# Streamed weight-piece sums, piece low parts and down-weight low parts moved from the Vector engine to GpSimd in the Strassen-style expert phase

A Trainium2 kernel in raw Bass, reviewed for correctness before it was run.

## The reference

~~~python
import numpy as np
import jax
import jax.numpy as jnp
def _softmax(x, axis=-1):
    return jax.nn.softmax(x, axis=axis)
def _gelu(x):
    return jax.nn.gelu(x, approximate=True)
def _silu(x):
    return jax.nn.silu(x)
def _sigmoid(x):
    return jax.nn.sigmoid(x)
def _layernorm(x, axis=-1, eps=1e-05):
    m = jnp.mean(x, axis=axis, keepdims=True)
    v = jnp.var(x, axis=axis, keepdims=True)
    return (x - m) / jnp.sqrt(v + eps)
def _scatter_add(tgt, idx, src, axis=0):
    return tgt.at[idx].add(src)
def _segment_sum(src, seg, n):
    return jax.ops.segment_sum(src, seg, n)
kernel_name = 'mk_xattn_ffn_d1_seqx_r4_43d380'
def setup_inputs(seed: int=0):
    np.random.seed(seed)
    _w = jnp.asarray
    def _rec_inputs():
        import jax
        import jax.numpy as jnp
        _rk = jax.random.key(seed)
        x = -7.109e-05 + 0.9999 * jax.random.normal(jax.random.fold_in(_rk, 1), (4, 512, 512), jnp.float32)
        _lenS = 512 - jax.random.randint(jax.random.fold_in(_rk, 7), (4,), 0, max(1, 512 // 4) + 1, jnp.int32)
        _lenS2 = 512 - jax.random.randint(jax.random.fold_in(_rk, 8), (4,), 0, max(1, 512 // 4) + 1, jnp.int32)
        _ctx_512P = jax.random.normal(jax.random.fold_in(_rk, 11), (4, 16, 128), jnp.float32)
        _ctx_512c = jax.random.dirichlet(jax.random.fold_in(_rk, 511), 0.3 * jnp.ones((16,), jnp.float32), (4, 512))
        _ctx_512t = jnp.einsum('bsk,bkd->bsd', _ctx_512c, _ctx_512P)
        _ctx_512t = _ctx_512t * jax.lax.rsqrt(jnp.mean(jnp.square(_ctx_512t)) + 1e-12) * 0.953939
        ctx_512 = 2.81802e-05 + 1.00001 * (_ctx_512t + 0.3 * jax.random.normal(jax.random.fold_in(_rk, 611), (4, 512, 128), jnp.float32))
        return (x, ctx_512)
    x, ctx_512 = _rec_inputs()
    def _L0_xattn_setup():
        import jax, jax.numpy as jnp
        import numpy as np
        EPS = 1e-06
        IMAGE_DIMS = 512
        key = jax.random.key(seed)
        k1, k2, k3 = jax.random.split(key, 3)
        B, I, J, D = (16, 512, 512, 128)
        p = jax.random.normal(k1, (B, I, J), dtype=jnp.float32)
        k_v = jax.random.normal(k2, (B, J, D), dtype=jnp.float32)
        W_k = jax.random.normal(k3, (D, D), dtype=jnp.float32) * (1.0 / np.sqrt(D))
        b_k = jnp.zeros((D,), dtype=jnp.float32)
        ln_gamma = jnp.ones((J,), dtype=jnp.float32)
        ln_beta = jnp.zeros((J,), dtype=jnp.float32)
        return {'p': p, 'k_v': k_v, 'W_k': W_k, 'b_k': b_k, 'ln_gamma': ln_gamma, 'ln_beta': ln_beta}
    _L0_xattn_all = _L0_xattn_setup()
    _L0_xattn_in = {k: v for k, v in _L0_xattn_all.items() if k in ('W_k', 'b_k', 'ln_gamma', 'ln_beta')}
    del _L0_xattn_all
    def _L0_ffn_setup():
        import jax, jax.numpy as jnp
        import numpy as np
        import math
        GOLDEN_CENTER = 1.0 / math.e
        GOLDEN_LOWER = 0.5 - math.log(4.0 / 3.0)
        GOLDEN_UPPER = 0.5
        B, T, D = (4, 256, 512)
        E = 8
        F = 2048 // (E // 2)
        R = 64
        NL = 2
        def _router_weights(x, Wr, temperature):
            logits = jnp.einsum('btd,de->bte', x, Wr)
            inhibition = jax.nn.sigmoid(logits / temperature)
            in_zone = (inhibition >= GOLDEN_LOWER) & (inhibition <= GOLDEN_UPPER)
            distance = jnp.abs(inhibition - GOLDEN_CENTER)
            w = jnp.exp(-distance / 0.1) * in_zone.astype(x.dtype)
            wsum = w.sum(axis=-1, keepdims=True)
            no_expert = wsum < 1e-08
            fb = jnp.exp(-distance / 0.3)
            _, top2 = jax.lax.top_k(fb, 2)
            fb_mask = jax.nn.one_hot(top2, E, dtype=x.dtype).sum(axis=-2)
            fb_w = fb * fb_mask
            fb_w = fb_w / jnp.clip(fb_w.sum(axis=-1, keepdims=True), 1e-08)
            w = jnp.where(no_expert, fb_w, w)
            return w / jnp.clip(w.sum(axis=-1, keepdims=True), 1e-08)
        key = jax.random.key(seed)
        ks = jax.random.split(key, 13)
        s = 0.02
        x = jax.random.normal(ks[0], (B, T, D), dtype=jnp.float32)
        Wg = jax.random.normal(ks[1], (E, D, F), dtype=jnp.float32) * s
        Wu = jax.random.normal(ks[2], (E, D, F), dtype=jnp.float32) * s
        Wd = jax.random.normal(ks[3], (E, F, D), dtype=jnp.float32) * s
        Ga = jax.random.normal(ks[4], (NL, D, R), dtype=jnp.float32) * s
        Gb = jax.random.normal(ks[5], (NL, R, F), dtype=jnp.float32) * s
        Ua = jax.random.normal(ks[6], (NL, D, R), dtype=jnp.float32) * s
        Ub = jax.random.normal(ks[7], (NL, R, F), dtype=jnp.float32) * s
        Da = jax.random.normal(ks[8], (NL, F, R), dtype=jnp.float32) * s
        Db = jax.random.normal(ks[9], (NL, R, D), dtype=jnp.float32) * s
        Wr = jax.random.normal(ks[10], (D, E), dtype=jnp.float32) * s
        temperature = jnp.ones((1,), dtype=jnp.float32)
        return {'x': x, 'Wg': Wg, 'Wu': Wu, 'Wd': Wd, 'Ga': Ga, 'Gb': Gb, 'Ua': Ua, 'Ub': Ub, 'Da': Da, 'Db': Db, 'Wr': Wr, 'temperature': temperature}
    _L0_ffn_all = _L0_ffn_setup()
    _L0_ffn_in = {k: v for k, v in _L0_ffn_all.items() if k in ('Wg', 'Wu', 'Wd', 'Ga', 'Gb', 'Ua', 'Ub', 'Da', 'Db', 'Wr', 'temperature')}
    del _L0_ffn_all
    return {'x': x, 'ctx_512': ctx_512, 'L0_xattn_W_k': _L0_xattn_in['W_k'], 'L0_xattn_b_k': _L0_xattn_in['b_k'], 'L0_xattn_ln_gamma': _L0_xattn_in['ln_gamma'], 'L0_xattn_ln_beta': _L0_xattn_in['ln_beta'], 'L0_ffn_Wg': _L0_ffn_in['Wg'], 'L0_ffn_Wu': _L0_ffn_in['Wu'], 'L0_ffn_Wd': _L0_ffn_in['Wd'], 'L0_ffn_Ga': _L0_ffn_in['Ga'], 'L0_ffn_Gb': _L0_ffn_in['Gb'], 'L0_ffn_Ua': _L0_ffn_in['Ua'], 'L0_ffn_Ub': _L0_ffn_in['Ub'], 'L0_ffn_Da': _L0_ffn_in['Da'], 'L0_ffn_Db': _L0_ffn_in['Db'], 'L0_ffn_Wr': _L0_ffn_in['Wr'], 'L0_ffn_temperature': _L0_ffn_in['temperature']}
def reference(x, ctx_512, L0_xattn_W_k, L0_xattn_b_k, L0_xattn_ln_gamma, L0_xattn_ln_beta, L0_ffn_Wg, L0_ffn_Wu, L0_ffn_Wd, L0_ffn_Ga, L0_ffn_Gb, L0_ffn_Ua, L0_ffn_Ub, L0_ffn_Da, L0_ffn_Db, L0_ffn_Wr, L0_ffn_temperature):
    import jax
    import jax.numpy as jnp
    def _L0_xattn_ref(p, k_v, W_k, b_k, ln_gamma, ln_beta):
        import jax, jax.numpy as jnp
        import numpy as np
        EPS = 1e-06
        IMAGE_DIMS = 512
        kv = k_v @ W_k.T + b_k
        out = jnp.einsum('bij,bjd->bid', p, kv)
        scale = IMAGE_DIMS ** (-0.5)
        sim = jnp.einsum('bid,bjd->bij', out, kv) * scale
        mu = jnp.mean(sim, axis=-1, keepdims=True)
        var = jnp.var(sim, axis=-1, keepdims=True)
        sim = (sim - mu) * jax.lax.rsqrt(var + EPS) * ln_gamma + ln_beta
        attn = jax.nn.softmax(sim, axis=-1)
        return attn
    def _L0_ffn_ref(x, Wg, Wu, Wd, Ga, Gb, Ua, Ub, Da, Db, Wr, temperature):
        import jax, jax.numpy as jnp
        import numpy as np
        import math
        GOLDEN_CENTER = 1.0 / math.e
        GOLDEN_LOWER = 0.5 - math.log(4.0 / 3.0)
        GOLDEN_UPPER = 0.5
        B, T, D = (4, 256, 512)
        E = 8
        F = 2048 // (E // 2)
        R = 64
        NL = 2
        def _router_weights(x, Wr, temperature):
            logits = jnp.einsum('btd,de->bte', x, Wr)
            inhibition = jax.nn.sigmoid(logits / temperature)
            in_zone = (inhibition >= GOLDEN_LOWER) & (inhibition <= GOLDEN_UPPER)
            distance = jnp.abs(inhibition - GOLDEN_CENTER)
            w = jnp.exp(-distance / 0.1) * in_zone.astype(x.dtype)
            wsum = w.sum(axis=-1, keepdims=True)
            no_expert = wsum < 1e-08
            fb = jnp.exp(-distance / 0.3)
            _, top2 = jax.lax.top_k(fb, 2)
            fb_mask = jax.nn.one_hot(top2, E, dtype=x.dtype).sum(axis=-2)
            fb_w = fb * fb_mask
            fb_w = fb_w / jnp.clip(fb_w.sum(axis=-1, keepdims=True), 1e-08)
            w = jnp.where(no_expert, fb_w, w)
            return w / jnp.clip(w.sum(axis=-1, keepdims=True), 1e-08)
        weights = _router_weights(x, Wr, temperature)
        gate = jnp.einsum('btd,edf->ebtf', x, Wg)
        up = jnp.einsum('btd,edf->ebtf', x, Wu)
        gate = gate.at[:NL].add(jnp.einsum('btd,edr,erf->ebtf', x, Ga, Gb))
        up = up.at[:NL].add(jnp.einsum('btd,edr,erf->ebtf', x, Ua, Ub))
        mid = jax.nn.silu(gate) * up
        out = jnp.einsum('ebtf,efd->ebtd', mid, Wd)
        out = out.at[:NL].add(jnp.einsum('ebtf,efr,erd->ebtd', mid[:NL], Da, Db))
        return jnp.einsum('bte,ebtd->btd', weights, out)
    x = x + _L0_xattn_ref(_layernorm(x, axis=-1), ctx_512, L0_xattn_W_k, L0_xattn_b_k, L0_xattn_ln_gamma, L0_xattn_ln_beta)
    x = x + _L0_ffn_ref(_layernorm(x, axis=-1), L0_ffn_Wg, L0_ffn_Wu, L0_ffn_Wd, L0_ffn_Ga, L0_ffn_Gb, L0_ffn_Ua, L0_ffn_Ub, L0_ffn_Da, L0_ffn_Db, L0_ffn_Wr, L0_ffn_temperature)
    return x
_drawn_inputs = setup_inputs
def setup_inputs(seed=0):
    import zlib
    import numpy as np
    out = dict(_drawn_inputs(seed))
    spreads = {'L0_xattn_b_k': (0.0, 0.8),
     'L0_xattn_ln_gamma': (1.0, 0.6),
     'L0_xattn_ln_beta': (0.0, 0.8)}
    factors = {'ctx_512': 8.0,
     'L0_xattn_W_k': 8.0,
     'L0_ffn_Ga': 8.0,
     'L0_ffn_Gb': 8.0,
     'L0_ffn_Ua': 8.0,
     'L0_ffn_Ub': 8.0,
     'L0_ffn_Da': 8.0,
     'L0_ffn_Db': 8.0}
    for name, (base, spread) in spreads.items():
        noise = np.random.default_rng([zlib.crc32(name.encode()), seed]).standard_normal(out[name].shape)
        drawn = base * np.exp(spread * noise) if base else spread * noise
        out[name] = jnp.asarray(drawn.astype(out[name].dtype))
    for name, factor in factors.items():
        out[name] = (out[name] * factor).astype(out[name].dtype)
    return out
~~~

## The kernel before

This version passed the check below.

Parts that the change does not touch are left out, as marked.

~~~python
import math
from contextlib import ExitStack
import concourse.bass as bass
from concourse import mybir
B, S, D = 4, 512, 512
C = 128
E, F, R = 8, 512, 64
P = 128
KT = D // P
FT = F // P
TT = S // P
NBLK = B
LORA_EXPERTS = 2
POSITIONS = E
PLAIN = E - LORA_EXPERTS
PAIRS = ((0, 1), (2, 3))
FIRST_HALF = -1
EARLIER = FT
UNIT_CREDIT = 2
BLOCK_CREDIT = 4
GOLDEN_CENTER = 1.0 / math.e
GOLDEN_LOWER = 0.5 - math.log(4.0 / 3.0)
Z_LOWER = math.log(GOLDEN_LOWER / (1.0 - GOLDEN_LOWER))
Z_UPPER = 2.0 ** -23
SCALE = 512.0 ** -0.5
LN_EPS = 1e-5
SIM_EPS = 1e-6
EPS_OF_VAR = SIM_EPS / SCALE ** 2
ROUTER_STEPS = 14
OUT_BANK = [0, 1]
SIM_BANK = [2, 3, 0, 1]
STEPS = 2 * (POSITIONS - 1)
SWAP = POSITIONS - 1
GATE, UP = 0, 1
BANK_B, BANK_C = 1, 2
COMBO = {1: 2, 2: 3, 3: 7, 4: 1, 5: 4, 6: 5, 7: 6}
C12, C11, C22, C21 = 0, 1, 2, 3
DOWN_ORDER = (0, 2, 1, 3)
LORA_JOBS = ((0, 2), (0, 0), (0, 1), (1, 2), (1, 0), (1, 1))
HALF = S // 2
FIRST, SECOND, WHOLE = slice(0, HALF), slice(HALF, S), slice(0, S)
def xattn_ffn_kernel(nc, x, xT, ctxT, wkT, bk, gamma, beta, wg, wu, wd, loraT, lora, wr, temperature, out):
    fp32 = mybir.dt.float32
    f32r = mybir.dt.float32r
    ALU = mybir.AluOpType
    ACT = mybir.ActivationFunctionType
    AX = mybir.AxisListType
    with ExitStack() as ctx:
        def sb(name, shape, dt=fp32):
            return ctx.enter_context(nc.sbuf_tensor(name, shape, dt))
        def sem(name):
            return ctx.enter_context(nc.semaphore(name))
        arena_at = nc.sbuf_base + (-nc.sbuf_base) % 32
        arena = sb("arena", [P, (32 + 64 + 72 + 16 + 16) * 256])
        KB = 1024
# ... lines 56 to 93 left out
        x_spill = nc.dram_tensor("x_spill", [2, 2, P, KT * S], fp32, kind="Internal").ap()
        x21_spill = nc.dram_tensor("x21_spill", [P, 2 * S], fp32, kind="Internal").ap()
        acc_spill = nc.dram_tensor("acc_spill", [P, 2 * TT * D], fp32, kind="Internal").ap()
        merged = nc.dram_tensor("merged", [LORA_EXPERTS, 3, 512, 512], fp32, kind="Internal").ap()
# ... lines 98 to 125 left out
        rw = sb("rw", [P, B * TT * E])
        def in_raw(first, n):
            return w_raw[:, :, :, :].rearrange("p m k c -> p (m k c)")[:, first * 512:(first + n) * 512]
        x_cols = in_raw(0, 4).rearrange("p (k i) -> p k i", k=4)
# ... lines 130 to 140 left out
        tiles = ctx.enter_context(nc.psum_tensor("tiles", [P, 4, 512], fp32))
        gate_up = ctx.enter_context(nc.psum_tensor("gate_up", [P, 4, 512], fp32))
# ... lines 143 to 236 left out
        def tile_of(a, t):
            return xacc[:, bass.ds((a * TT + t) * D, D)]
        def plain(ap):
            return ap.bitcast(fp32)
        def logitsT_of(a):
# ... lines 242 to 265 left out
        def _(sp):
# ... lines 267 to 269 left out
            def load_piece(j):
                k, m, f = j // 4, j % 4 // 2, j % 2
                source = weights_of(k, m).rearrange("(k p) f -> p k f", p=P)
                for g, cols in ((0, f + 2), (1, f)):
                    sp.dma_start(piece[j % 3][:, 2 * g:2 * g + 2, :].rearrange("p g (k c) -> p (g k) c", k=2),
                                 source[:, :, cols * P:(cols + 1) * P]).then_inc(piece_loaded[j % 3], 16)
            def load_next_piece(j):
                if j < 4 * STEPS:
                    sp.wait_ge(p_mm[4], j - 2)
                    load_piece(j)
            def load_wd(k):
                sp.dma_start(wd_raw[:, :, :], weights_of(k, 2).rearrange("(k p) f -> p k f", p=P)).then_inc(wd_loaded, 16)
            def load_lora(job):
                e, m = LORA_JOBS[job]
# ... lines 284 to 323 left out
            def store_x(a):
                sp.wait_ge(xT_lo_ready, (a + 1) * TT)
                for part, xT_part in enumerate((xT_hi, xT_lo)):
                    sp.dma_start(x_spill[a - 2, part, :, :], plain(xT_part[:, a * KT * S:(a + 1) * KT * S])).then_inc(x_stored, 16)
            def quadrant(b, part, first):
                return x_spill[b, part, :, first * S:(first + 2) * S]
            def load_back(slot, source):
                sp.dma_start(x_back[:, slot, :], source).then_inc(x_back_loaded, 16)
# ... lines 332 to 348 left out
            store_merged(0)
            for k in range(1, STEPS):
                if k < len(LORA_JOBS):
                    sp.wait_ge(merged_stored, 16 * k)
                    load_lora(k)
                if k == SWAP - 1:
                    sp.wait_ge(merged_stored, 16 * len(LORA_JOBS))
                    load_back(0, quadrant(1, 0, 0))
# ... lines 357 to 359 left out
                load_next_piece(4 * k + 2)
                if k == SWAP:
                    sp.wait_ge(d_mm, 8 * k)
                    load_wd(k)
# ... lines 364 to 367 left out
                load_next_piece(4 * k + 3)
                if k == SWAP - 1:
                    sp.wait_ge(sums_made, 6)
                    load_back(1, quadrant(0, 0, 0))
                    load_back(3, quadrant(0, 1, 0))
                    sp.dma_start(x21_spill, x_back[:, 2, :]).then_inc(x21_stored, 16)
                load_next_piece(4 * k + 4)
                if k == SWAP - 1:
                    sp.wait_ge(sums_made, 7)
                    sp.wait_ge(x21_stored, 16)
                    load_back(3, quadrant(1, 0, 2))
                    load_back(2, quadrant(1, 1, 2))
                if k != SWAP:
                    sp.wait_ge(d_mm, 8 * k)
                    load_wd(k)
                if k == SWAP - 1:
                    sp.wait_ge(sums_made, 8)
                    load_back(2, x21_spill)
# ... lines 386 to 388 left out
            for i in range(2 * TT):
                store_out(2 * TT + i, 8 * (STEPS - 1) + i + 1)
            sp.wait_ge(stored, 16 * B * TT)
        @block.gpsimd
        def _(pool):
            nc.gpsimd.memset(ident[:, :], 0.0).then_inc(consts_made, 1)
            nc.gpsimd.memset(below[:, :, :], 1.0).then_inc(consts_made, 1)
            nc.gpsimd.memset(neg_half[:, :], -0.5).then_inc(consts_made, 1)
            nc.gpsimd.memset(fold[:, :], 0.0).then_inc(consts_made, 1)
            pool.wait_ge(consts_made, 4)
            nc.gpsimd.affine_select(out=ident[:, :], in_=ident[:, :], compare_op=ALU.not_equal, fill=1.0,
                                    base=0, pattern=[[-1, P]], channel_multiplier=1).then_inc(masks_made, 1)
            nc.gpsimd.affine_select(out=below[:, :, :], in_=below[:, :, :], compare_op=ALU.is_gt, fill=0.0,
                                    base=0, pattern=[[1, E], [-1, E]], channel_multiplier=0).then_inc(masks_made, 1)
            for i in range(2):
                nc.gpsimd.affine_select(out=fold[:, :], in_=fold[:, :], compare_op=ALU.not_equal, fill=1.0,
                                        base=-i * E, pattern=[[-1, E]], channel_multiplier=1).then_inc(masks_made, 1)
                pool.wait_ge(masks_made, i + 3)
            pool.sem_inc(lo_made, UNIT_CREDIT)
            def inverse_root(a, i):
                pool.wait_ge(var_ready[i], a + 2)
                nc.gpsimd.tensor_tensor(rstd[:, i, :], var[:, i, :], neg_half[:, :], ALU.pow)\
                  .then_inc(rstd_ready[i], 1)
            def half_inverse_root(h, i):
                cols = slice(2 * h, 2 * h + 2)
                pool.wait_ge(var_ready[i], h + 1)
                nc.gpsimd.tensor_tensor(rstd[:, i, cols], var[:, i, cols], neg_half[:, cols], ALU.pow)\
                  .then_inc(rstd_ready[i], 1)
            def low_part(n, f, tokens=WHOLE):
                pool.wait_ge(hi_made, n * FT + f + 1 + EARLIER)
                if tokens == WHOLE:
                    pool.wait_ge(down_mm, n * TT + BLOCK_CREDIT)
                nc.gpsimd.tensor_tensor(mid_lo[:, f, tokens], mid[:, f % 2, tokens], plain(mid_hi[:, f, tokens]),
                                        ALU.subtract).then_inc(lo_made, 1)
            def first_gate_up_low_parts(pieces):
                for f in pieces:
                    cols = slice(f * P, (f + 1) * P)
                    pool.wait_ge(w_hi_made, f + 1)
                    for m in range(2):
                        ins = nc.gpsimd.tensor_tensor(w_lo[:, m, :, cols], first_raw(m)[:, :, cols],
                                                      plain(w_hi[:, m, :, cols]), ALU.subtract)
                    ins.then_inc(w_gu_ready, 1)
            def first_down_low_part(k):
                pool.wait_ge(w_hi_made, 5)
                ins = nc.gpsimd.tensor_tensor(w_lo[:, 2, k, :], first_raw(2)[:, k, :], plain(w_hi[:, 2, k, :]), ALU.subtract)
                if k == FT - 1:
                    ins.then_inc(w_d_ready, 1)
            def load_again(b, first, product):
                pool.wait_ge(p_mm[product], 4 * SWAP)
                cols = slice((b * KT + first) * S, (b * KT + first + 2) * S)
                for part, xT_part in enumerate((xT_hi, xT_lo)):
                    pool.dma_start(xT_part[:, cols], x_spill[b, part, :, first * S:(first + 2) * S].bitcast(f32r)).then_inc(x_again[product], 16)
            half_inverse_root(0, 1)
            half_inverse_root(1, 1)
            first_gate_up_low_parts((0,))
            half_inverse_root(0, 2)
            first_gate_up_low_parts((1, 2, 3))
            for f in range(FT):
                low_part(FIRST_HALF, f, FIRST)
                if f == 0:
                    half_inverse_root(1, 2)
                first_down_low_part(f)
            def first_expert(n, tokens=WHOLE):
                low_part(n, 0, tokens)
                inverse_root(n + 1, 1)
                low_part(n, 1, tokens)
                low_part(n, 2, tokens)
                inverse_root(n + 1, 2)
                low_part(n, 3, tokens)
            first_expert(0, SECOND)
            for n in range(1, B - 1):
                first_expert(n)
            for f in range(FT):
                low_part(B - 1, f)
            pool.wait_ge(x_stored, 64)
            load_again(0, 0, 1)
            load_again(1, 2, 3)
            load_again(0, 2, 2)
        @block.scalar
        def _(act):
            act.dma_start(wkT_sb, wkT).then_inc(wk_loaded, 16)
            act.dma_start(bk_col[:, :], bk.rearrange("(d o) -> d o", o=1)).then_inc(bk_loaded, 16)
            act.wait_ge(consts_made, 4)
            nc.scalar.activation(half_less_center[:, :], neg_half[:, 0:1], ACT.Copy, scale=2 * GOLDEN_CENTER - 1)\
              .then_inc(center_made, 1)
            def split_gate_up(g, f, src):
                cols = slice(f * P, (f + 1) * P)
                for m in range(2):
                    ins = nc.scalar.activation(w_hi[:, m, :, cols], src(m)[:, :, cols], ACT.Copy)
                ins.then_inc(w_hi_made, 1)
            def split_down(src):
                nc.scalar.activation(w_hi[:, 2, :, :], src(2), ACT.Copy).then_inc(w_hi_made, 1)
            def raw(m):
                return w_raw[:, m, :, :]
            def unit(n, f, tokens=WHOLE):
                u = n * FT + f + EARLIER
                act.wait_ge(gu_mm, u + 1)
                act.wait_ge(mid_made, u - 1 + UNIT_CREDIT)
                nc.scalar.activation(silu[:, f % 2, tokens], gate_up[:, 2 * (f % 2), tokens], ACT.Silu)\
                  .then_inc(silu_made, 1)
                act.wait_ge(mid_made, u + 1 + UNIT_CREDIT)
                if tokens == WHOLE:
                    act.wait_ge(down_mm, n * TT + BLOCK_CREDIT)
                nc.scalar.activation(mid_hi[:, f, tokens], mid[:, f % 2, tokens], ACT.Copy).then_inc(hi_made, 1)
            def center_context(a):
                act.wait_ge(ctx_sum_made, a + 1)
                reach(act, kv_mm, 2 * a)
                nc.scalar.activation(ctx_centered, ctxT_sb, ACT.Identity, scale=float(S), bias=neg_ctx_sum[:, 0:1])\
                  .then_inc(ctx_centered_made, 1)
            def copy_kv(a):
                act.wait_ge(kv_mm, 2 * a + 1)
                act.wait_ge(out_mm, 2 * a)
                nc.scalar.activation(kv, gate_up[:, 2, :].rearrange("p (j d) -> p j d", j=4), ACT.Copy, scale=1.0 / S)\
                  .then_inc(kv_ready, 1)
            def copy_kvT(a):
                act.wait_ge(kv_mm, 2 * a + 2)
                reach(act, sim_mm, a * TT)
                nc.scalar.activation(kvT, gate_up[:, 3, :], ACT.Identity, bias=bk_col[:, 0:1]).then_inc(kvT_ready, 1)
            def copy_outT(a, banks):
                for h in range(2):
                    act.wait_ge(out_mm, 2 * a + h + 1)
                    nc.scalar.activation(outT[:, h * HALF:(h + 1) * HALF], banks[:, OUT_BANK[h], 0:HALF], ACT.Copy)\
                      .then_inc(outT_ready, 1)
# ... lines 512 to 587 left out
            def piece_high_part(j):
                if j < 4 * STEPS:
                    act.wait_ge(piece_summed, 4 * j + 4)
                    nc.scalar.activation(piece_hi[j % 3][:, :, :], piece[j % 3][:, 1:8, :], ACT.Copy)\
                       .then_inc(piece_hi_made, 1)
            def wd_high_part(k):
                act.wait_ge(wd_loaded, 16 * k + 16)
                nc.scalar.activation(wd_hi[:, :, :], wd_raw[:, :, :], ACT.Copy).then_inc(wd_hi_made, 1)
            def copy_p1(j):
                act.wait_ge(p_mm[1], j + 1)
# ... lines 598 to 702 left out
        def _(dve):
# ... lines 704 to 707 left out
            def spread(i, mv, a, scale, eps, plus=None):
# ... lines 709 to 714 left out
                nc.vector.scalar_tensor_tensor(var[:, i, :], mv[:, :, 1], scale, var[:, i if plus is None else plus, :],
                                               ALU.mult, ALU.add).then_inc(var_ready[i], 1)
            def normalise(a, t, out_after):
                if t == 0 and out_after:
# ... lines 719 to 721 left out
                nc.vector.tensor_scalar(xn[t], tile_of(a, t), mv3[:, t, 0:1], rstd[:, 2, t:t + 1],
                                        ALU.subtract, ALU.mult).then_inc(xn_ready, 1)
            def x_low_part(a, t, bank):
                dve.wait_ge(xT_hi_ready, a * TT + t + 1)
                cols = slice(t * P, (t + 1) * P)
                nc.vector.tensor_tensor(block_of(xT_lo, a)[:, :, cols], bank.rearrange("p (k i) -> p k i", k=KT),
                                        plain(block_of(xT_hi, a)[:, :, cols]), ALU.subtract).then_inc(xT_lo_ready, 1)
            def half_stats(h, i, mv, scale, eps, source, plus=None):
                pair = slice(2 * h, 2 * h + 2)
# ... lines 731 to 739 left out
                nc.vector.scalar_tensor_tensor(var[:, i, pair], mv[:, pair, 1], scale, var[:, i if plus is None else plus, pair],
                                               ALU.mult, ALU.add).then_inc(var_ready[i], 1)
            def context_sum(a):
                dve.wait_ge(ctx_loaded, 16 * a + 16)
                reach(dve, ctx_centered_made, a)
                nc.vector.tensor_reduce(neg_ctx_sum[:, :], ctxT_sb, AX.X, ALU.add, negate=True).then_inc(ctx_sum_made, 1)
            def x_stats(a):
                first = isinstance(a, int) and a == 0
# ... lines 748 to 766 left out
            def read_scores(ts):
                for t in ts:
                    nc.vector.scalar_tensor_tensor(zt[:, t, :], tiles[:, SIM_BANK[t], :], mv2[:, t, 0:1], gamma_sb[:, :],
                                                   ALU.subtract, ALU.mult).then_inc(sim_read, 1)
            def sim_norm(a, pair, rstd_count=None):
                dve.wait_ge(rstd_ready[1], a + 2 if rstd_count is None else rstd_count)
                for t in pair:
                    dve.wait_ge(sim_read, a * TT + t + 1)
                    nc.vector.scalar_tensor_tensor(zt[:, t, :], zt[:, t, :], rstd[:, 1, t:t + 1], beta_sb[:, :],
                                                   ALU.mult, ALU.add).then_inc(z_ready, 1)
            def row_maxima(a, pair):
                for t in pair:
# ... lines 779 to 781 left out
            def add_attention(a, ts=range(TT)):
                for t in ts:
# ... lines 784 to 786 left out
                    nc.vector.scalar_tensor_tensor(tile_of(a, t), zt[:, t, :], rsum[:, t:t + 1], tile_of(a, t),
                                                   ALU.mult, ALU.add).then_inc(x2_ready, 1)
            def ln2_stats(a):
                dve.wait_ge(x2_ready, a * TT + TT)
# ... lines 791 to 844 left out
            def accumulate(n, b, s):
                for t in range(TT):
                    dve.wait_ge(down_mm, n * TT + t + 1 + BLOCK_CREDIT)
                    nc.vector.scalar_tensor_tensor(tile_of(b, t), tiles[:, t, :],
                                                   rw[:, bass.ds((b * TT + t) * E + s, 1)], tile_of(b, t),
                                                   ALU.mult, ALU.add).then_inc(acc_done, 1)
            def split_gate_up(g, f, src):
                cols = slice(f * P, (f + 1) * P)
# ... lines 853 to 863 left out
            def lora_a_low_part(job):
                dve.wait_ge(lora_hi, 2 * job + 2)
                nc.vector.tensor_tensor(lora_a_split[R:2 * R, :], lora_a[R:2 * R, :], plain(lora_a_split[R:2 * R, :]),
                                        ALU.subtract).then_inc(lora_a_split_done, 1)
            def add_lora(job):
                dve.wait_ge(lora_mm, job + 1)
                for h in range(2):
                    part = lora_w[:, 2 * h:2 * h + 2, :]
                    nc.vector.tensor_tensor(part, part, tiles[:, 2 * h:2 * h + 2, :], ALU.add).then_inc(lora_added, 1)
            def piece_sums(j):
                if j >= 4 * STEPS:
                    return
                w = piece[j % 3]
                a21, a22, a11, a12, s1, s2, s3, s4 = (w[:, i, :] for i in range(8))
                dve.wait_ge(piece_loaded[j % 3], 32 * (j // 3 + 1))
                nc.vector.tensor_tensor(s1, a21, a22, ALU.add).then_inc(piece_summed, 1)
                nc.vector.tensor_tensor(s3, a11, a21, ALU.subtract).then_inc(piece_summed, 1)
                dve.wait_ge(piece_summed, 4 * j + 1)
                nc.vector.tensor_tensor(s2, s1, a11, ALU.subtract).then_inc(piece_summed, 1)
                dve.wait_ge(piece_summed, 4 * j + 3)
                nc.vector.tensor_tensor(s4, a12, s2, ALU.subtract).then_inc(piece_summed, 1)
            def piece_low_part(j):
                if j >= 4 * STEPS:
                    return
                dve.wait_ge(piece_hi_made, j + 1)
                for first, last in ((1, 5), (5, 8)):
                    ins = nc.vector.tensor_tensor(piece_lo[j % 3][:, first:last, :], piece[j % 3][:, first:last, :],
                                                  plain(piece_hi[j % 3][:, first - 1:last - 1, :]), ALU.subtract)
                ins.then_inc(piece_ready, 1)
            def wd_low_part(k):
                dve.wait_ge(wd_hi_made, k + 1)
                for h in range(2):
                    part = slice(2 * h, 2 * h + 2)
                    ins = nc.vector.tensor_tensor(wd_lo[:, part, :], wd_raw[:, part, :], plain(wd_hi[:, part, :]),
                                                  ALU.subtract)
                ins.then_inc(wd_ready, 1)
            def c_target(k, which, m, c):
                if which == GATE:
# ... lines 902 to 930 left out
            def add_down(k, h):
                b, s = 2 * (k // SWAP) + h, 1 + k % SWAP
                for t in range(TT):
                    dve.wait_ge(d_mm, 8 * k + 4 * h + t + 1)
                    nc.vector.scalar_tensor_tensor(tile_of(b, t), tiles[:, t, :],
                                                   rw[:, (b * TT + t) * E + s:(b * TT + t) * E + s + 1], tile_of(b, t),
                                                   ALU.mult, ALU.add).then_inc(d_added, 1)
            def difference(to, left, right):
                nc.vector.tensor_tensor(to, left, right, ALU.subtract).then_inc(t_made, 1)
            def t_low_part(made, to, source, hi):
                dve.wait_ge(t_hi_made, made)
                nc.vector.tensor_tensor(to, source, plain(hi), ALU.subtract).then_inc(x_ready, 1)
            t3 = slice(KT * S, KT * S + 2 * S)
            def x_sum(to, a, first):
                cols = slice((a * KT + first) * S, (a * KT + first + 2) * S)
                nc.vector.tensor_tensor(tx_sum[:, to, :], plain(xT_hi[:, cols]), plain(xT_lo[:, cols]), ALU.add)\
                  .then_inc(sums_made, 1)
            def back_sum(to, other, loaded):
                dve.wait_ge(x_back_loaded, 16 * loaded)
                nc.vector.tensor_tensor(x_back[:, to, :], x_back[:, to, :], x_back[:, other, :], ALU.add).then_inc(sums_made, 1)
            def mid_low_part(k, m, c):
                dve.wait_ge(mids_hi_made, 8 * k + 4 * m + c + 1)
# ... lines 953 to 972 left out
            def scores_of(t):
                return tiles[:, SIM_BANK[t], :]
            def x_of(t):
                return tile_of(0, t)
            dve.wait_ge(var_ready[0], 1)
            half_stats(0, 1, mv2, 1.0, 0.0, scores_of, plus=0)
# ... lines 979 to 1051 left out
            read_logits(B - 1, tiles)
            x_sum(0, 0, 2)
            router(B - 1)
            unit(B - 1, 2)
            dve.wait_ge(sums_made, 4)
            dve.wait_ge(t_made, 3)
            difference(tx_sum[:, 0, :], tx_sum[:, 0, :], tx_sum[:, 2, :])
            piece_sums(0)
            t_low_part(1, tx_lo[:, 1, :], tx_sum[:, 1, :], tx_hi[:, 1, :])
            unit(B - 1, 3)
            t_low_part(3, tx_lo[:, 2, :], tx_sum[:, 2, :], tx_hi[:, 2, :])
            t_low_part(2, xT_lo[:, t3], t3_sum[:, :], xT_hi[:, t3])
            t_low_part(4, tx_lo[:, 0, :], tx_sum[:, 0, :], tx_hi[:, 0, :])
            piece_low_part(0)
            piece_sums(1)
            piece_low_part(1)
            dve.wait_ge(rw_ready, B)
            accumulate(B - 1, B - 1, 0)
            for k in range(STEPS):
                j = 4 * k
                lora = k < len(LORA_JOBS)
                if k > 0:
                    combine(k - 1, UP, 1, C22)
                    make_mid(k - 1, 1, C11)
                    mid_low_part(k - 1, 1, C12)
                    make_mid(k - 1, 1, C22)
                    mid_low_part(k - 1, 1, C11)
                if k == SWAP:
                    dve.wait_ge(x_back_loaded, 16 * 9)
                    dve.wait_ge(t_made, 7)
                    difference(x_back[:, 2, :], x_back[:, 2, :], x_back[:, 3, :])
                    mid_low_part(k - 1, 1, C22)
                    make_mid(k - 1, 1, C21)
                    t_low_part(5, tx_lo[:, 1, :], x_back[:, 1, :], tx_hi[:, 1, :])
                    t_low_part(6, tx_lo[:, 2, :], x_back[:, 3, :], tx_hi[:, 2, :])
                    mid_low_part(k - 1, 1, C21)
                    t_low_part(7, xT_lo[:, t3], x_back[:, 0, :], xT_hi[:, t3])
                    piece_sums(j + 1)
                    t_low_part(8, tx_lo[:, 0, :], x_back[:, 2, :], tx_hi[:, 0, :])
                    piece_low_part(j + 1)
                    add_down(k - 1, 0)
                    add_down(k - 1, 1)
                elif k > 0:
                    mid_low_part(k - 1, 1, C22)
                    make_mid(k - 1, 1, C21)
                    piece_sums(j + 1)
                if k in (0, SWAP):
                    for c in (C12, C11, C22):
                        combine(k, GATE, 0, c)
                    piece_sums(j + 2)
                    piece_low_part(j + 2)
                    combine(k, GATE, 1, C12)
                    combine(k, GATE, 1, C11)
                    wd_low_part(k)
                    combine(k, GATE, 1, C22)
                    piece_sums(j + 3)
                    if lora:
                        lora_a_low_part(k)
                        lora_b_low_part(k)
                    combine(k, UP, 0, C12)
                    piece_low_part(j + 3)
                else:
                    combine(k, GATE, 0, C12)
                    mid_low_part(k - 1, 1, C21)
                    combine(k, GATE, 0, C11)
                    combine(k, GATE, 0, C22)
                    piece_low_part(j + 1)
                    piece_sums(j + 2)
                    piece_low_part(j + 2)
                    if k == SWAP - 1:
                        back_sum(0, 1, 4)
                        back_sum(2, 3, 4)
                    if k == SWAP + 1:
                        dve.wait_ge(acc_loaded, 16)
                    add_down(k - 1, 0)
                    piece_sums(j + 3)
                    combine(k, GATE, 1, C12)
                    combine(k, GATE, 1, C11)
                    piece_low_part(j + 3)
                    combine(k, GATE, 1, C22)
                    if k == SWAP - 1:
                        back_sum(1, 3, 6)
                        dve.wait_ge(sums_made, 7)
                        difference(x_back[:, 1, :], x_back[:, 0, :], x_back[:, 1, :])
                        back_sum(3, 2, 8)
                        dve.wait_ge(sums_made, 8)
                        difference(x_back[:, 0, :], x_back[:, 3, :], x_back[:, 0, :])
                        dve.wait_ge(t_made, 6)
                        difference(x_back[:, 3, :], x_back[:, 3, :], x_back[:, 1, :])
                    add_down(k - 1, 1)
                    if lora:
                        lora_a_low_part(k)
                        lora_b_low_part(k)
                    piece_sums(j + 4)
                    combine(k, UP, 0, C12)
                if k == 0:
                    dve.wait_ge(down_mm, BLOCK_CREDIT + B * TT)
                combine(k, UP, 0, C11)
                make_mid(k, 0, C12)
                combine(k, UP, 0, C22)
                make_mid(k, 0, C11)
                mid_low_part(k, 0, C12)
                make_mid(k, 0, C22)
                mid_low_part(k, 0, C11)
                if k in (0, SWAP):
                    if lora:
                        add_lora(k)
                    mid_low_part(k, 0, C22)
                    piece_sums(j + 4)
                    make_mid(k, 0, C21)
                    piece_low_part(j + 4)
                else:
                    piece_low_part(j + 4)
                    mid_low_part(k, 0, C22)
                    wd_low_part(k)
                    if lora:
                        add_lora(k)
                    make_mid(k, 0, C21)
                combine(k, UP, 1, C12)
                mid_low_part(k, 0, C21)
                combine(k, UP, 1, C11)
                make_mid(k, 1, C12)
            k = STEPS - 1
            combine(k, UP, 1, C22)
            make_mid(k, 1, C11)
            mid_low_part(k, 1, C12)
            make_mid(k, 1, C22)
            mid_low_part(k, 1, C11)
            mid_low_part(k, 1, C22)
            make_mid(k, 1, C21)
            mid_low_part(k, 1, C21)
            add_down(k, 0)
            add_down(k, 1)
        @block.tensor
        def _(pe):
            pe.sem_inc(down_mm, BLOCK_CREDIT)
            def three_passes(dst, w_h, w_l, x_h, x_l, first, last):
                nc.tensor.matmul(dst, w_h, x_h, start=first, stop=False)
                nc.tensor.matmul(dst, w_h, x_l, start=False, stop=False)
                return nc.tensor.matmul(dst, w_l, x_h, start=False, stop=last)
            def project_kv(a):
                pe.wait_ge(ctx_centered_made, a + 1)
                for j in range(4):
                    ins = nc.tensor.matmul(gate_up[:, 2, j * C:(j + 1) * C], ctx_centered[:, j * P:(j + 1) * P], wkT_sb,
                                           start=True, stop=True)
                ins.then_inc(kv_mm, 1)
            def project_kvT(a):
                nc.tensor.matmul(gate_up[:, 3, :], wkT_sb, ctxT_sb, start=True, stop=True).then_inc(kv_mm, 1)
            def transpose_tile(dst, src):
                for k in range(KT):
                    ins = nc.tensor.transpose(dst[:, k * P:(k + 1) * P], src[:, k * P:(k + 1) * P], ident[:, :])
                ins.then_inc(transposed, 1)
            def x_times_kv(a, h, banks):
                pe.wait_ge(xT_loaded, 16 * a + 16)
                pe.wait_ge(kv_ready, a + 1)
                for j in range(4):
                    ins = nc.tensor.matmul(banks[:, OUT_BANK[h], 0:HALF], kv[:, j, :],
                                           x_cols[:, j, h * HALF:(h + 1) * HALF], start=(j == 0), stop=(j == 3))
                ins.then_inc(out_mm, 1)
            def scores(a, t):
# ... lines 1212 to 1231 left out
            def unit(n, b, f, tokens=WHOLE, tiles_made=None):
                pe.wait_ge(mid_made, n * FT + f - 1 + EARLIER + UNIT_CREDIT)
                p = f % 2
                cols = slice(f * P, (f + 1) * P)
                x_hi, x_lo = block_of(xT_hi, b), block_of(xT_lo, b)
                if tiles_made is not None:
                    pe.wait_ge(xT_hi_ready, tiles_made)
                    reach(pe, xT_lo_ready, tiles_made - 2)
                for m in range(2):
                    dst = gate_up[:, 2 * p + m, tokens]
                    for k in range(KT):
                        nc.tensor.matmul(dst, w_hi[:, m, k, cols], x_hi[:, k, tokens], start=(k == 0), stop=False)
                        nc.tensor.matmul(dst, w_lo[:, m, k, cols], x_hi[:, k, tokens], start=False, stop=False)
                if tiles_made is not None:
                    pe.wait_ge(xT_lo_ready, tiles_made)
                for m in range(2):
# ... lines 1248 to 1251 left out
            def down(n, f):
                pe.wait_ge(lo_made, n * FT + f + 1 + EARLIER + UNIT_CREDIT)
                for t in range(TT):
                    if f == 0:
                        pe.wait_ge(acc_done, n * TT + t + 1)
                    toks = slice(t * P, (t + 1) * P)
                    ins = three_passes(tiles[:, t, :], mid_hi[:, f, toks], mid_lo[:, f, toks],
                                       w_hi[:, 2, f, :], w_lo[:, 2, f, :], f == 0, f == FT - 1)
                    if f == FT - 1:
                        ins.then_inc(down_mm, 1)
            def low_rank(job):
# ... lines 1263 to 1268 left out
                for k in range(4):
                    rows = slice(k * P, (k + 1) * P)
                    nc.tensor.matmul(tiles[:, k, :], lora_a_split[:, rows], lora_b_hi[:, :], start=True, stop=False)
                    ins = nc.tensor.matmul(tiles[:, k, :], lora_a_split[:, rows], lora_b_lo[:, :], start=False, stop=True)
                ins.then_inc(lora_mm, 1)
            def product(j, i, dst, first=False, last=False):
                hi, lo = piece_hi[j % 3], piece_lo[j % 3]
                for kt in range(2):
                    cols = slice(kt * P, (kt + 1) * P)
                    w_h, w_l = hi[:, COMBO[i] - 1, cols], lo[:, COMBO[i], cols]
                    x_h, x_l = x_operand(i, kt)
                    nc.tensor.matmul(dst, w_h, x_h, start=first and kt == 0, stop=False, skip_group_check=True)
                    nc.tensor.matmul(dst, w_l, x_h, start=False, stop=False, skip_group_check=True)
                    ins = nc.tensor.matmul(dst, w_h, x_l, start=False, stop=last and kt == 1, skip_group_check=True)
                ins.then_inc(p_mm[i], 1)
            def fourth(j):
                pe.wait_ge(c_made[C22], j + 1)
                product(j, 4, gate_bank(j), last=True)
            def quad(j, pending):
                k = j // 4
                swap = k == SWAP and j % 4 == 0
                start = j == 0
                pe.wait_ge(piece_ready, j + 1)
                if j >= 2:
                    before = j - 2
# ... lines 1294 to 1332 left out
            def down_half(k, h, pending):
                pe.wait_ge(wd_ready, k + 1)
                r = 2 * k + h
                if r == 0:
# ... lines 1337 to 1446 left out
def kernel(**inputs):
# ... lines 1448 to 1469 left out
    for name, value in given.items():
        a = _np.ascontiguousarray(value)
        arrays[f"in_{name}_dram"] = a
        args.append(nc.dram_tensor(f"in_{name}_dram", a.shape, _mybir.dt.from_np(a.dtype), kind="ExternalInput").ap())
    args.append(nc.dram_tensor("out_0_dram", (B, S, D), _mybir.dt.float32, kind="ExternalOutput").ap())
# ... lines 1475 to 1478 left out
~~~

## The change

The Vector engine carries most of the elementwise work of the expert phase. The change gives GpSimd, idle there apart from the reload DMAs, the operand sums of each weight piece, the low parts of the pieces, and the low part of the down weights. The helpers are copied to the GpSimd block with the same waits and increments, in the same order per step. The Vector engine keeps pieces 0 and 1 and the piece after the swap, besides its combines, mids, accumulation and LoRA work.

~~~diff
--- before.py
+++ after.py
@@ -437,8 +437,35 @@
                 pool.wait_ge(p_mm[product], 4 * SWAP)
                 cols = slice((b * KT + first) * S, (b * KT + first + 2) * S)
                 for part, xT_part in enumerate((xT_hi, xT_lo)):
                     pool.dma_start(xT_part[:, cols], x_spill[b, part, :, first * S:(first + 2) * S].bitcast(f32r)).then_inc(x_again[product], 16)
+            def piece_sums(j):
+                if j >= 4 * STEPS:
+                    return
+                w = piece[j % 3]
+                a21, a22, a11, a12, s1, s2, s3, s4 = (w[:, i, :] for i in range(8))
+                pool.wait_ge(piece_loaded[j % 3], 32 * (j // 3 + 1))
+                nc.gpsimd.tensor_tensor(s1, a21, a22, ALU.add).then_inc(piece_summed, 1)
+                nc.gpsimd.tensor_tensor(s3, a11, a21, ALU.subtract).then_inc(piece_summed, 1)
+                pool.wait_ge(piece_summed, 4 * j + 1)
+                nc.gpsimd.tensor_tensor(s2, s1, a11, ALU.subtract).then_inc(piece_summed, 1)
+                pool.wait_ge(piece_summed, 4 * j + 3)
+                nc.gpsimd.tensor_tensor(s4, a12, s2, ALU.subtract).then_inc(piece_summed, 1)
+            def piece_low_part(j):
+                if j >= 4 * STEPS:
+                    return
+                pool.wait_ge(piece_hi_made, j + 1)
+                for first, last in ((1, 5), (5, 8)):
+                    ins = nc.gpsimd.tensor_tensor(piece_lo[j % 3][:, first:last, :], piece[j % 3][:, first:last, :],
+                                                  plain(piece_hi[j % 3][:, first - 1:last - 1, :]), ALU.subtract)
+                ins.then_inc(piece_ready, 1)
+            def wd_low_part(k):
+                pool.wait_ge(wd_hi_made, k + 1)
+                for h in range(2):
+                    part = slice(2 * h, 2 * h + 2)
+                    ins = nc.gpsimd.tensor_tensor(wd_lo[:, part, :], wd_raw[:, part, :], plain(wd_hi[:, part, :]),
+                                                  ALU.subtract)
+                ins.then_inc(wd_ready, 1)
             half_inverse_root(0, 1)
             half_inverse_root(1, 1)
             first_gate_up_low_parts((0,))
             half_inverse_root(0, 2)
@@ -460,11 +487,27 @@
                 first_expert(n)
             for f in range(FT):
                 low_part(B - 1, f)
             pool.wait_ge(x_stored, 64)
-            load_again(0, 0, 1)
-            load_again(1, 2, 3)
-            load_again(0, 2, 2)
+            for k in range(STEPS):
+                j = 4 * k
+                if k == SWAP:
+                    load_again(0, 0, 1)
+                    load_again(1, 2, 3)
+                    load_again(0, 2, 2)
+                if k not in (0, SWAP):
+                    piece_sums(j + 1)
+                    piece_low_part(j + 1)
+                piece_sums(j + 2)
+                piece_low_part(j + 2)
+                if k in (0, SWAP):
+                    wd_low_part(k)
+                piece_sums(j + 3)
+                piece_low_part(j + 3)
+                piece_sums(j + 4)
+                piece_low_part(j + 4)
+                if k not in (0, SWAP):
+                    wd_low_part(k)
         @block.scalar
         def _(act):
             act.dma_start(wkT_sb, wkT).then_inc(wk_loaded, 16)
             act.dma_start(bk_col[:, :], bk.rearrange("(d o) -> d o", o=1)).then_inc(bk_loaded, 16)
@@ -1093,42 +1136,31 @@
                     add_down(k - 1, 1)
                 elif k > 0:
                     mid_low_part(k - 1, 1, C22)
                     make_mid(k - 1, 1, C21)
-                    piece_sums(j + 1)
                 if k in (0, SWAP):
                     for c in (C12, C11, C22):
                         combine(k, GATE, 0, c)
-                    piece_sums(j + 2)
-                    piece_low_part(j + 2)
                     combine(k, GATE, 1, C12)
                     combine(k, GATE, 1, C11)
-                    wd_low_part(k)
                     combine(k, GATE, 1, C22)
-                    piece_sums(j + 3)
                     if lora:
                         lora_a_low_part(k)
                         lora_b_low_part(k)
                     combine(k, UP, 0, C12)
-                    piece_low_part(j + 3)
                 else:
                     combine(k, GATE, 0, C12)
                     mid_low_part(k - 1, 1, C21)
                     combine(k, GATE, 0, C11)
                     combine(k, GATE, 0, C22)
-                    piece_low_part(j + 1)
-                    piece_sums(j + 2)
-                    piece_low_part(j + 2)
                     if k == SWAP - 1:
                         back_sum(0, 1, 4)
                         back_sum(2, 3, 4)
                     if k == SWAP + 1:
                         dve.wait_ge(acc_loaded, 16)
                     add_down(k - 1, 0)
-                    piece_sums(j + 3)
                     combine(k, GATE, 1, C12)
                     combine(k, GATE, 1, C11)
-                    piece_low_part(j + 3)
                     combine(k, GATE, 1, C22)
                     if k == SWAP - 1:
                         back_sum(1, 3, 6)
                         dve.wait_ge(sums_made, 7)
@@ -1141,9 +1173,8 @@
                     add_down(k - 1, 1)
                     if lora:
                         lora_a_low_part(k)
                         lora_b_low_part(k)
-                    piece_sums(j + 4)
                     combine(k, UP, 0, C12)
                 if k == 0:
                     dve.wait_ge(down_mm, BLOCK_CREDIT + B * TT)
                 combine(k, UP, 0, C11)
@@ -1156,15 +1187,11 @@
                 if k in (0, SWAP):
                     if lora:
                         add_lora(k)
                     mid_low_part(k, 0, C22)
-                    piece_sums(j + 4)
                     make_mid(k, 0, C21)
-                    piece_low_part(j + 4)
                 else:
-                    piece_low_part(j + 4)
                     mid_low_part(k, 0, C22)
-                    wd_low_part(k)
                     if lora:
                         add_lora(k)
                     make_mid(k, 0, C21)
                 combine(k, UP, 1, C12)
~~~

## The check

The check is the build for the chip, then a run in the instruction-level simulator with its race detector on. The run must end, and the outputs must be finite and agree with the reference within bounds. The ways it can end:

A. it passes
B. a data race: two accesses to the same memory (SBUF, PSUM or DRAM) that nothing orders, a PSUM bank conflict among them
C. a semaphore race: a wait that different increments can meet, or an increment or clear that is not ordered with a wait and can change what the wait sees
D. deadlock or hang: instructions wait on each other for ever, whether the build finds the cycle, the simulator stops, or the run times out
E. NaN or inf turns up in an output or on the way
F. wrong values: finite, but they differ from the reference by more than the check allows
G. a read of memory that was never written or still holds another tile's data, or an access out of bounds
H. the build refuses the kernel: no space, an operand or instruction that the hardware rules do not allow, or a check of the builder such as low-precision accumulation
I. the chip stops the program with an error

## The review, before the run

**Who does which piece.**
- The Vector engine does 0 and 1 before the loop, and 29 (`piece_sums(j + 1)` under `if k == SWAP`, j = 28).
- GpSimd does 2, 3, 4 at k = 0, four pieces per step for k = 1..6 (5 to 28), then 30, 31, 32 at k = 7, then the rest.
- Each piece is done exactly once, and the `j >= 4 * STEPS` guard remains. The totals of `piece_summed` (4 per piece), `piece_ready` (1 per piece) and `wd_ready` (1 per k) are unchanged.

**`piece_summed`: least trust.** Every wait on it is a cumulative count that assumes pieces finish in index order. One in-order engine used to provide that order. Now two engines increment the semaphore.

What orders GpSimd's piece 2 after the Vector engine's piece 1?
- GpSimd first passes `low_part(B - 1, 3)`. That follows the Vector engine's `unit(B - 1, 3)`, so only piece 0 is known to be summed.
- It then passes `pool.wait_ge(x_stored, 64)` and `piece_loaded[2] >= 32`.
- By `load_next_piece`, loading piece 2 would need only `p_mm[4] >= 0`. The actual first load is in lines not shown.
- No visible wait covers piece 1's sums.

After `unit(B - 1, 3)` the Vector engine still runs three `t_low_part` calls and `piece_low_part(0)` before `piece_sums(1)`. GpSimd has one 512-column subtract, so it probably arrives first.

With numbers: piece 0 leaves the count at 4. GpSimd's s1 and s3 of piece 2 can make it 6.
- The Vector engine's `dve.wait_ge(piece_summed, 4 * j + 1)` for j = 1 wants 5. It is met without piece 1's s1, so s2 may read s1 unordered. The Trainium skill's VectorE page says that a same-engine read-after-write still needs a semaphore.
- ScalarE's `act.wait_ge(piece_summed, 4 * j + 4)` for j = 1 wants 8. It is met by 4 + 2 from GpSimd + s1 and s3 of piece 1. ScalarE then copies `piece[1][:, 1:8, :]` before s2 and s4 are written.

**`piece_ready`.** This too is now incremented by both engines. `pe.wait_ge(piece_ready, j + 1)` for j = 1 wants 2, for low part 0 and low part 1. Low part 2 waits for `piece_hi_made >= 3`, which proves that piece 1 was summed and copied.

**Around the swap.** GpSimd's piece 30 needs `load_again` (`p_mm[...] >= 28`) and its load (`p_mm[4] >= 28`). Neither waits for the Vector engine's piece 29. The Vector engine's wait for 117 can be met by 116 plus one increment from piece 30. Even if hidden start-up waits order pieces 1 and 2, this second handover remains.

**Steady state, found safe.**
- Reuse of `piece` and `piece_lo` slots is gated by `p_mm[4] >= j - 2` through the load, as before.
- `wd_lo` is gated by `d_mm >= 8 * k`, then load, then `wd_hi_made`. Only GpSimd increments `wd_ready`.
- GpSimd's own s1→s2→s4 chain has its waits, and partitions line up.
- All operands are in SBUF, the inputs are fp32, and the subtract has the same form as the existing `low_part`.

**First use of aliased arena space, doubtful.** The Vector engine's `accumulate(B - 1, ...)` used to precede `piece_lo[2]` and `wd_lo`, so all `down_mm` was complete. GpSimd has no such wait. If those views overlie `w_lo[:, 2]` or `mid_lo`, only ScalarE's or SP's hidden waits protect them.

**Deadlock.** GpSimd's order is a subsequence of the old Vector order. `load_again` needs only products up to piece 27, whose operands GpSimd has already made. No cycle appears, and early counts cannot block.

**Numerics.** The operations and formulas are unchanged; only bad ordering could alter values. The ambiguous wait comes before the data conflict it allows, so the semaphore report is likelier first.

Chances: A 5%, B 17%, C 70%, D 3%, E 1%, F 2%, G 1%, H 1%, I 0%.

Forecast: C

## The result

The version failed with a semaphore race.

~~~text
SemaphoreRace: DVE (I-3239) waits for semaphore $190 piece_summed >= 5, which can be met by Pool (I-543) (incremented it to 5) and also by DVE (I-3236) (incremented it to 7), DVE (I-3237) (incremented it to 8): on hardware the wait may pass after either.
~~~

## The repair

A later version passed the same check. Against the failing version:

~~~diff
--- before.py
+++ after.py
@@ -207,21 +207,21 @@
         x_back_loaded = sem("x_back_loaded")
         x_again = {product: sem(f"x_again{product}") for product in (1, 2, 3)}
         sums_made = sem("sums_made")
         t_made = sem("t_made")
         t_hi_made = sem("t_hi_made")
         x_ready = sem("x_ready")
         acc_stored = sem("acc_stored")
         acc_loaded = sem("acc_loaded")
         piece_loaded = [sem(f"piece_loaded{i}") for i in range(3)]
-        piece_summed = sem("piece_summed")
+        piece_summed = [sem(f"piece_summed{i}") for i in range(3)]
         piece_hi_made = sem("piece_hi_made")
-        piece_ready = sem("piece_ready")
+        piece_ready = [sem(f"piece_ready{i}") for i in range(3)]
         wd_loaded = sem("wd_loaded")
         wd_hi_made = sem("wd_hi_made")
         wd_ready = sem("wd_ready")
         p_mm = [None] + [sem(f"p{i}_mm") for i in range(1, 8)]
         s1_made = sem("s1_made")
         p5_made = sem("p5_made")
         u2_made = sem("u2_made")
         c_made = [sem(f"c_made{i}") for i in range(3)]
         gates_made = sem("gates_made")
@@ -438,32 +438,32 @@
                 cols = slice((b * KT + first) * S, (b * KT + first + 2) * S)
                 for part, xT_part in enumerate((xT_hi, xT_lo)):
                     pool.dma_start(xT_part[:, cols], x_spill[b, part, :, first * S:(first + 2) * S].bitcast(f32r)).then_inc(x_again[product], 16)
             def piece_sums(j):
                 if j >= 4 * STEPS:
                     return
                 w = piece[j % 3]
                 a21, a22, a11, a12, s1, s2, s3, s4 = (w[:, i, :] for i in range(8))
                 pool.wait_ge(piece_loaded[j % 3], 32 * (j // 3 + 1))
-                nc.gpsimd.tensor_tensor(s1, a21, a22, ALU.add).then_inc(piece_summed, 1)
-                nc.gpsimd.tensor_tensor(s3, a11, a21, ALU.subtract).then_inc(piece_summed, 1)
-                pool.wait_ge(piece_summed, 4 * j + 1)
-                nc.gpsimd.tensor_tensor(s2, s1, a11, ALU.subtract).then_inc(piece_summed, 1)
-                pool.wait_ge(piece_summed, 4 * j + 3)
-                nc.gpsimd.tensor_tensor(s4, a12, s2, ALU.subtract).then_inc(piece_summed, 1)
+                nc.gpsimd.tensor_tensor(s1, a21, a22, ALU.add).then_inc(piece_summed[j % 3], 1)
+                nc.gpsimd.tensor_tensor(s3, a11, a21, ALU.subtract).then_inc(piece_summed[j % 3], 1)
+                pool.wait_ge(piece_summed[j % 3], 4 * (j // 3) + 1)
+                nc.gpsimd.tensor_tensor(s2, s1, a11, ALU.subtract).then_inc(piece_summed[j % 3], 1)
+                pool.wait_ge(piece_summed[j % 3], 4 * (j // 3) + 3)
+                nc.gpsimd.tensor_tensor(s4, a12, s2, ALU.subtract).then_inc(piece_summed[j % 3], 1)
             def piece_low_part(j):
                 if j >= 4 * STEPS:
                     return
                 pool.wait_ge(piece_hi_made, j + 1)
                 for first, last in ((1, 5), (5, 8)):
                     ins = nc.gpsimd.tensor_tensor(piece_lo[j % 3][:, first:last, :], piece[j % 3][:, first:last, :],
                                                   plain(piece_hi[j % 3][:, first - 1:last - 1, :]), ALU.subtract)
-                ins.then_inc(piece_ready, 1)
+                ins.then_inc(piece_ready[j % 3], 1)
             def wd_low_part(k):
                 pool.wait_ge(wd_hi_made, k + 1)
                 for h in range(2):
                     part = slice(2 * h, 2 * h + 2)
                     ins = nc.gpsimd.tensor_tensor(wd_lo[:, part, :], wd_raw[:, part, :], plain(wd_hi[:, part, :]),
                                                   ALU.subtract)
                 ins.then_inc(wd_ready, 1)
             half_inverse_root(0, 1)
             half_inverse_root(1, 1)
@@ -624,19 +624,19 @@
             unit(B - 1, 0)
             unit(B - 1, 1)
             router_functions(B - 1)
             unit(B - 1, 2)
             def t_high_part(to, source, made):
                 act.wait_ge(t_made, made)
                 nc.scalar.activation(to, source, ACT.Copy).then_inc(t_hi_made, 1)
             def piece_high_part(j):
                 if j < 4 * STEPS:
-                    act.wait_ge(piece_summed, 4 * j + 4)
+                    act.wait_ge(piece_summed[j % 3], 4 * (j // 3) + 4)
                     nc.scalar.activation(piece_hi[j % 3][:, :, :], piece[j % 3][:, 1:8, :], ACT.Copy)\
                        .then_inc(piece_hi_made, 1)
             def wd_high_part(k):
                 act.wait_ge(wd_loaded, 16 * k + 16)
                 nc.scalar.activation(wd_hi[:, :, :], wd_raw[:, :, :], ACT.Copy).then_inc(wd_hi_made, 1)
             def copy_p1(j):
                 act.wait_ge(p_mm[1], j + 1)
                 reach(act, c_made[C11], j)
                 nc.scalar.activation(s1_sb[:, :], gate_bank(j), ACT.Copy).then_inc(s1_made, 1)
@@ -913,32 +913,32 @@
                 for h in range(2):
                     part = lora_w[:, 2 * h:2 * h + 2, :]
                     nc.vector.tensor_tensor(part, part, tiles[:, 2 * h:2 * h + 2, :], ALU.add).then_inc(lora_added, 1)
             def piece_sums(j):
                 if j >= 4 * STEPS:
                     return
                 w = piece[j % 3]
                 a21, a22, a11, a12, s1, s2, s3, s4 = (w[:, i, :] for i in range(8))
                 dve.wait_ge(piece_loaded[j % 3], 32 * (j // 3 + 1))
-                nc.vector.tensor_tensor(s1, a21, a22, ALU.add).then_inc(piece_summed, 1)
-                nc.vector.tensor_tensor(s3, a11, a21, ALU.subtract).then_inc(piece_summed, 1)
-                dve.wait_ge(piece_summed, 4 * j + 1)
-                nc.vector.tensor_tensor(s2, s1, a11, ALU.subtract).then_inc(piece_summed, 1)
-                dve.wait_ge(piece_summed, 4 * j + 3)
-                nc.vector.tensor_tensor(s4, a12, s2, ALU.subtract).then_inc(piece_summed, 1)
+                nc.vector.tensor_tensor(s1, a21, a22, ALU.add).then_inc(piece_summed[j % 3], 1)
+                nc.vector.tensor_tensor(s3, a11, a21, ALU.subtract).then_inc(piece_summed[j % 3], 1)
+                dve.wait_ge(piece_summed[j % 3], 4 * (j // 3) + 1)
+                nc.vector.tensor_tensor(s2, s1, a11, ALU.subtract).then_inc(piece_summed[j % 3], 1)
+                dve.wait_ge(piece_summed[j % 3], 4 * (j // 3) + 3)
+                nc.vector.tensor_tensor(s4, a12, s2, ALU.subtract).then_inc(piece_summed[j % 3], 1)
             def piece_low_part(j):
                 if j >= 4 * STEPS:
                     return
                 dve.wait_ge(piece_hi_made, j + 1)
                 for first, last in ((1, 5), (5, 8)):
                     ins = nc.vector.tensor_tensor(piece_lo[j % 3][:, first:last, :], piece[j % 3][:, first:last, :],
                                                   plain(piece_hi[j % 3][:, first - 1:last - 1, :]), ALU.subtract)
-                ins.then_inc(piece_ready, 1)
+                ins.then_inc(piece_ready[j % 3], 1)
             def wd_low_part(k):
                 dve.wait_ge(wd_hi_made, k + 1)
                 for h in range(2):
                     part = slice(2 * h, 2 * h + 2)
                     ins = nc.vector.tensor_tensor(wd_lo[:, part, :], wd_raw[:, part, :], plain(wd_hi[:, part, :]),
                                                   ALU.subtract)
                 ins.then_inc(wd_ready, 1)
             def c_target(k, which, m, c):
                 if which == GATE:
@@ -1309,19 +1309,19 @@
                     ins = nc.tensor.matmul(dst, w_h, x_l, start=False, stop=last and kt == 1, skip_group_check=True)
                 ins.then_inc(p_mm[i], 1)
             def fourth(j):
                 pe.wait_ge(c_made[C22], j + 1)
                 product(j, 4, gate_bank(j), last=True)
             def quad(j, pending):
                 k = j // 4
                 swap = k == SWAP and j % 4 == 0
                 start = j == 0
-                pe.wait_ge(piece_ready, j + 1)
+                pe.wait_ge(piece_ready[j % 3], j // 3 + 1)
                 if j >= 2:
                     before = j - 2
                     if before % 4 < 2:
                         pe.wait_ge(gates_made, 8 * (before // 4) + 4 * (before % 4) + 4)
                     else:
                         pe.wait_ge(mids_made, 8 * (before // 4) + 4 * (before % 4 - 2) + 4)
                 if swap:
                     pe.wait_ge(x_again[1], 32)
                 product(j, 1, gate_bank(j), first=True)
~~~

## Why

**The fault.** `piece_summed` is one running count over all pieces. Each wait on it (`4 * j + 1`, `4 * j + 3`, `4 * j + 4`) assumes that every piece below j has given its four increments and that no later piece has given any. That held while one in-order engine summed all the pieces. The change leaves pieces 0, 1 and 29 on the Vector engine and gives the rest to GpSimd. Both copies of `piece_sums` still increment the same semaphore, and no wait shown puts GpSimd's piece 2 after the Vector engine's piece 1.

**The arithmetic of the message.** The waits in `piece_sums` want 4j + 1 or 4j + 3. Only `4 * j + 1` with j = 1 gives 5, so the waiter is the Vector engine's `dve.wait_ge(piece_summed, 4 * j + 1)` for piece 1.

- Piece 0 brings the count to 4.
- GpSimd, starting its loop at k = 0 with `piece_sums(j + 2)`, sums piece 2. Its first increment makes 5 (Pool I-543). The step to 6 is not named; GpSimd's s3 of piece 2 fits.
- The Vector engine's s1 and s3 of piece 1 make 7 and 8 (I-3236 and I-3237).

The wait for 5 was meant to mean "s1 of piece 1 is written". In this run it was already met before that s1 had added anything. Two engines that nothing orders can each meet it, which is what the tool reports.

At 8, two more waits for piece 1 are met too early. The Vector engine's wait for 7 can pass before s2 has counted. ScalarE's `act.wait_ge(piece_summed, 4 * j + 4)` wants 8 and can pass with s2 and s4 unwritten. The tool named only the first wait.

**The repair.** It makes `piece_summed` an array of three, indexed `j % 3`, with targets `4 * (j // 3) + ...`. Piece 2 then counts on slot 2 and piece 1 on slot 1, so neither can meet the other's wait.

Within a slot, the order comes from existing lines. `sp.wait_ge(p_mm[4], j - 2)` holds the load of piece j until product 4 of piece j - 3 has finished. `quad` waits for the piece's low part before its products, the low part waits for `piece_hi_made`, and ScalarE waits for all four sums. The next piece's sums wait for its load. So a slot's increments are ordered even where the engine changes: piece 0 to 3, 1 to 4, 26 to 29, 29 to 32. By this reading it cures the ordering and does not merely silence the report.

The same diff splits `piece_ready` and rewrites `quad`'s wait as `piece_ready[j % 3], j // 3 + 1`. The tool never named that semaphore. By reading, its shared count too was incremented by both engines. `piece_hi_made` and `wd_ready` stay single and sound, each incremented by one engine. Every line of the repair belongs to one of the two splits.

**Not settled.** Splitting only `piece_summed` was not run, so no run proves the `piece_ready` half necessary. The report does not mention the handover at pieces 29 and 30. That `fourth(j)` runs after `quad(j)` on TensorE rests on lines left out.

## On a chip

Yes, it could: ScalarE may copy piece 1 before s2 and s4 are written, and s4 may issue straight after s2 without a working wait, which can put wrong values in `piece_hi` or in s4 with no error. The first rests on the code's counts and on the tool's words "on hardware the wait may pass after either". The second rests also on the Trainium skill's page "VectorE: DVE Perf Modes", which measured stale same-engine reads without a semaphore, though of a `[P, 1]` statistic and of a tile's tail, not of a whole operand such as s2; neither was run on a chip.

## The review in hindsight

The review was right. The deciding step was to ask "What orders GpSimd's piece 2 after the Vector engine's piece 1?", to find no visible wait, and then to put numbers on it: "GpSimd's s1 and s3 of piece 2 can make it 6", so the wait for 5 is met without piece 1's s1. The tool's 5, 7 and 8 are that same sequence.

One point could be sharper. For the harm it said "s2 may read s1 unordered" and cited the same-engine read-after-write rule. That holds as a rule, but the same skill page reports that one intervening VectorE op removed the stale read in the cases it measured, and s3 stands between s1 and s2. The sharper case is s4, which reads s2 directly behind it; at a count of 8 its wait for 7 is already met. The ScalarE case that the review gave stands as written.

Its doubt about the first use of aliased arena space was not borne out: the repaired version adds no wait there and passed the check.

## What to carry to other kernels

When part of a sequence moves to another engine, list every semaphore that both engines now increment, and check each cumulative wait for which increments can reach its number. Unless something orders the producers, a running count short of its final total does not show which items are done; helpers copied with the same waits and the same totals do not by themselves keep that order. One repair gives each buffer slot its own semaphore, counted by `j // slots`; check then that each reuse of a slot waits for the consumer of its previous item, and that this consumer waited for all of that item's increments. Check the handover points first, where neighbouring items belong to different engines.
